# A change to a kernel

A Trainium2 kernel in raw Bass. Each change is traced through the code before it is run; then its result is given, and at the end why.

## The kernel

This version passes the check below. Parts that the changes do not touch are left out, as marked.

~~~python
from contextlib import ExitStack
import concourse.bass as bass
from concourse import mybir
F32 = mybir.dt.float32
F32R = mybir.dt.float32r
BF16 = mybir.dt.bfloat16
F16 = mybir.dt.float16
I32 = mybir.dt.int32
ALU = mybir.AluOpType
ACT = mybir.ActivationFunctionType
AX_X = mybir.AxisListType.X
P = 128
WINDOW = 48
GC = 4
# ... lines 15 to 18 left out
STAGES = 4
COUNT_HOTS = 3
SEG_RING = 1024
ACT_HOTS = 3
POOL_REL = ((0,),)
DENSE = 0.43
ROW_PAIRS = 2
HALF, HALVES = 2, 3
RING0, RING = 4, 4
SG = 4
DW = 3
CHUNK_W = 16
HTILE = 4
ATILES = 2
EARLY = 10
COUNT_BUFS = 4
# ... lines 35 to 41 left out
def gnn_program(nc, x, src, dst, typ, rel, msg_w, msg_b, upd_w, upd_b, gate_w, gate_b,
                W1l, b1l, W1r, W2l, b2l, W2r, out):
    N, D = x.shape
    E = src.shape[0]
    NREL = rel.shape[0]
# ... lines 47 to 49 left out
    NB = ceil_div(N, P)
# ... lines 51 to 55 left out
    NG = ceil_div(NCH, GC)
    EB = ceil_div(NG * GC, P)
    RK = next(k for k in range(ceil_div(NREL, P), NREL + 1) if NREL % k == 0)
    RP = NREL // RK
    ROUNDS = ceil_div(N, WINDOW)
    WD = max(1, round(DENSE * NG / (SG * DW)))
    G0 = NG - WD * DW * SG
# ... lines 63 to 65 left out
    SGC = SG * GC
    SGW = 8 * ceil_div(int(SGC * P * N / E) + 24, 8)
    HH = ceil_div(NB, 2)
    TPW = ceil_div(NB, HTILE)
    HPW = ceil_div(NB, HALF)
    assert G0 > 0 and DW * SGW <= 512 and HH * CHUNK_W <= 512 and NG <= 508 and NDP <= 512
    AGGW = NB * P + max(WINDOW, WIDE, SGW)
# ... lines 73 to 87 left out
    counts = nc.dram_tensor("edge_counts", (WD * DW, P, NB, SGW), BF16, kind="Internal").ap()
    tables = [nc.dram_tensor(f"table_h{k}", (N, D), F32, kind="Internal").ap() for k in (1, 2, 3)]
    with ExitStack() as ctx:
# ... lines 91 to 96 left out
                   "rel_f": RK * RW, "rel_rest": RK * RW, "idx_f": 2 * NDP}
        arena = sb("arena", [P, max(DH * AGGW, sum(arena_w.values()))])
        agg = arena[:, 0:DH * AGGW].rearrange("p (h n) -> p h n", h=DH)
        pass0_w = {"rows": RING0 * GC * TW, "msg": 2 * GC * (D + SETW), "rel_rows": RING0 * max(map(len, POOL_REL)) * RW,
                   "types_i": 3 * GC * P, "types_h": GC * P}
        made_w = max(GC - len(i) for i in POOL_REL) * P
# ... lines 103 to 111 stand in the diff
        row_w = {"block_rows": max(NB * TW, sum(pass0_w.values()), sum(fast_w.values())), "seg_row": AGGW}
        rows_arena = sb("rows_arena", [P, max(sum(row_w.values()), sum(late_w.values()))])
        assert sum(seg_w.values()) <= rows_arena.shape[1] - row_w["block_rows"]
        x_rows = rows_arena[:, 0:NB * TW].rearrange("p (b f) -> p b f", f=TW)
        node_rows = rows_arena[:, 0:NB * D].rearrange("p (b f) -> p b f", f=D)
        def lent_rows(name, rows=P, widths=pass0_w):
            at = sum(w for n, w in list(widths.items())[:list(widths).index(name)])
            return rows_arena[0:rows, at:at + widths[name]]
        def lent_seg(name, rows=P):
            at = row_w["block_rows"] + sum(w for n, w in list(seg_w.items())[:list(seg_w).index(name)])
            return rows_arena[0:rows, at:at + seg_w[name]]
# ... lines 123 to 128 left out
        base_int = sb("base_int", [1, NG], I32)
# ... lines 130 to 134 left out
        wT = {n: sb(f"wT_{n}", [P, DH, D]) for n in ("msg", "upd")}
        bias = {n: sb(f"bias_{n}", [P, D]) for n in ("msg", "upd", "b1l", "b2l")}
# ... lines 137 to 143 left out
        iota_key = sb("iota_key", [P, NB * CHUNK_W], F16)
# ... lines 145 to 148 left out
        rel_pairs = rel_pairs_all[0:RP, :, :, :]
        type_id = sb("type_id", [RP, RK], F32, pass0)
        type_neg = sb("type_neg", [RP, RK], F32, pass0)
        seg_row = lent_rows("seg_row", SETW, row_w)
        pick = sb("pick", [SETW, 2], F32, pass0)
        setup = ExitStack()
        def lent(name, rows=P):
            at = sum(w for n, w in list(arena_w.items())[:list(arena_w).index(name)])
# ... lines 157 to 163 left out
        check_w = {"iota_key": NB * CHUNK_W, "chunk_out": 2 * NDP, "outside": 2 * NG * GC}
        assert sum(check_w.values()) <= AGGW
        check = lent_rows("seg_row", P, row_w)
# ... lines 167 to 176 left out
        w_raw = {n: w_all[:, i] for i, n in enumerate(("msg", "upd", "W1l", "W1r", "W2l", "W2r"))}
        blades = lent("blades").rearrange("p (a k i) -> p a k i", a=2, k=4)
        rel_sb = lent("rel_sb", RP).rearrange("p (k f) -> p k f", k=RK)
        rel_f = lent("rel_f", RP).rearrange("p (k f) -> p k f", k=RK)
        rel_rest = lent("rel_rest", RP).rearrange("p (k f) -> p k f", k=RK)
        gate_row = sb("gate_row", [RP, D], F32, setup)
        gate_bias = sb("gate_bias", [RP, 1], F32, setup)
        gate = sb("gate", [RP, 4, RK], F32, setup)
        dsrc = sb("dsrc", [P, 3, NB], F32, setup)
        upd_turned = sb("upd_turned", [P, D], F32, setup)
        TS = 7
# ... lines 188 to 218 left out
        s_tab = sem("s_tab")
# ... lines 220 to 222 left out
        batches = [(b, min(TS, NB - b)) for b in range(0, NB, TS)]
        w_order = ["W1l", "W1r", "W2l", "W2r", "msg", "upd"]
# ... lines 225 to 238 left out
        def out_dmas(b0, n):
            full = max(0, min(n, NFULL - b0))
            return (1 if full else 0) + (1 if full < n else 0)
# ... lines 242 to 259 left out
        with nc.Block() as block:
            @block.sync
            def _(sp):
# ... lines 263 to 271 left out
                if NREM:
                    sp.dma_start(x_rows[0:NREM, NB - 1, 0:D], x[NFULL * P:N, :]).then_inc(s_x, 16)
                sp.wait_ge(s_wT_cp, len(plain_names))
                for n in plain_names:
                    sp.dma_start(weights[n][:, :, :], wT[n][:, :, :]).then_inc(s_turned_w, 16)
                sp.wait_ge(s_rel_f, 1)
                sp.dma_start(table_rel.rearrange("(k p) f -> p k f", p=RP), rel_f).then_inc(s_rel_tab, 16)
# ... lines 279 to 285 stand in the diff
                act.dma_start(rel_sb, rel.rearrange("(k p) f -> p k f", p=RP)).then_inc(s_rel, 16)
                act.dma_start(gate_row[:], gate_w[0:1, :].to_broadcast([RP, D])).then_inc(s_rel, 16)
                act.dma_start(gate_bias[:], gate_b.rearrange("(a b) -> a b", a=1).to_broadcast([RP, 1])).then_inc(s_rel, 16)
                for h in range(2):
                    for a, w in enumerate((msg_w, upd_w)):
                        act.dma_start(blades[h * C:(h + 1) * C, a], w.rearrange("k o i -> o k i")).then_inc(s_w, 16)
                for n, w in plain_w.items():
                    act.dma_start(w_raw[n], w.rearrange("(h p) i -> p h i", p=P)).then_inc(s_w, 16)
                for n, v in (("msg", msg_b.rearrange("a c -> (a c)")), ("upd", upd_b.rearrange("a c -> (a c)")), ("b1l", b1l), ("b2l", b2l)):
# ... lines 295 to 321 left out
            def _(pool):
                done = [0]
                def step(ins):
                    done[0] += 1
                    ins.then_inc(s_pool, 1)
                    pool.wait_ge(s_pool, done[0])
# ... lines 328 to 334 left out
                pool.iota(iota_key_f, pattern=[[1, NB * CHUNK_W]], base=0, channel_multiplier=0,
# ... lines 336 to 338 left out
                pool.iota(type_id[:], pattern=[[RP, RK]], base=0, channel_multiplier=1,
# ... lines 340 to 343 left out
                for a, n in enumerate(("msg", "upd")):
# ... lines 345 to 351 left out
                    pool.sem_inc(s_K, 1)
# ... lines 353 to 362 left out
                pool.sem_inc(s_gate_in, 1)
# ... lines 364 to 367 left out
                pool.sem_inc(s_rel_f, 1)
# ... lines 369 to 381 left out
            def _(dve):
                done = [0]
                def step(ins):
                    done[0] += 1
                    ins.then_inc(s_v, 1)
                    dve.wait_ge(s_v, done[0])
# ... lines 388 to 400 left out
                dve.tensor_scalar(idx_bits[:, 0, :], src_idx[:], P - 1, None, ALU.bitwise_and)
# ... lines 402 to 405 left out
                def window_base():
# ... lines 407 to 410 left out
                    dve.sem_inc(s_first_cp, 1)
# ... lines 412 to 435 left out
                    step(dve.scalar_tensor_tensor(out=src_dst_key[:], in0=idx_f[:, 1, :], scalar=float(CHUNK_W),
                                                  in1=from_first, op0=ALU.mult, op1=ALU.add))
                    step(dve.tensor_copy(src_lo[:], idx_f[:, 0, :]))
                    for rows, c0, c1 in real:
                        if c1 > c0:
                            c0, c1 = max(c0, C0) - C0, c1 - C0
                            dve.tensor_scalar(chunk_out[0:rows, 0, c0:c1], from_first[0:rows, c0:c1], 0.0, None, ALU.is_lt)
                            step(dve.tensor_scalar(chunk_out[0:rows, 1, c0:c1], from_first[0:rows, c0:c1],
                                                   float(CHUNK_W - 1), None, ALU.is_gt))
# ... lines 445 to 451 left out
                    step(dve.tensor_scalar(chunk_row[:, 0, 0:ND], outside[0:1, 0, 0:ND], float(SGW - CHUNK_W), None,
# ... lines 453 to 458 left out
                def window_rounds():
# ... lines 460 to 465 left out
                    dve.tensor_copy(base_int[:, :], base0[0:1, :])
# ... lines 467 to 501 left out
                for i, (b0, n) in enumerate(batches):
# ... lines 503 to 508 left out
            def _(pe):
# ... lines 510 to 516 left out
                for i in range(n_hist):
# ... lines 518 to 526 left out
                    if i == at_turn_w:
                        pe.wait_ge(s_w, 16 * n_w_dmas)
                        for j, n in enumerate(w_order):
                            if n in ("msg", "upd"):
                                pe.wait_ge(s_K, 1 if n == "msg" else 2)
# ... lines 532 to 561 left out
        def pass0_tiles():
            return (lent_rows("types_i", RP).bitcast(I32).rearrange("p (r e) -> p r e", r=3),
                    lent_rows("types_h", RP).bitcast(F16).rearrange("p (r e) -> p r e", r=2),
                    lent_rows("msg").rearrange("p (r c f) -> p r c f", r=2, c=GC))
# ... lines 566 to 571 left out
        def edge_pass(k):
# ... lines 573 to 576 left out
            with ExitStack() as tmp, ExitStack() as rctx:
                def lsem(name):
                    return rctx.enter_context(nc.semaphore(f"{name}_{k}"))
                rows = (lent_rows("rows").rearrange("p (r c f) -> p r c f", r=ring, c=GC) if first
# ... lines 581 to 589 left out
                if first:
                    types_i, types_h, msg = pass0_tiles()
                    type_hot = sb("type_hot", [RP, 2, RK, GC * P], F32R, tmp)
# ... lines 593 to 614 left out
                def rows_full(g):
                    return 16 * sum(chunks_of(i) for i in range(g % ring, g + 1, ring))
                seg_bank = [bank[4], bank[5]]
                rounds = nc.values_load(rounds_int[0:1, 0:1], min_val=1, max_val=ROUNDS)
                with nc.Fori(0, rounds) as _round:
                    with nc.Block() as block:
# ... lines 621 to 632 left out
                        def _(sp):
                            if first:
                                sp.wait_ge(s_init, 1)
                                for g in range(NG):
# ... lines 637 to 639 left out
                                    sp.dma_start(types_i[:, g % 3, 0:n],
                                                 typ[g * GC * P:g * GC * P + n].rearrange("(a e) -> a e", a=1)
                                                 .to_broadcast([RP, n])).then_inc(s_types[g % 2], 16)
# ... lines 643 to 650 left out
                        def _(act):
                            if first:
                                for g in range(NG):
# ... lines 654 to 656 left out
                                    act.copy(types_h[:, g % 2, :], types_i[:, g % 3, :]).then_inc(s_types_h, 1)
# ... lines 658 to 665 left out
                        def _(dve):
# ... lines 667 to 670 left out
                            dve.tensor_copy(base_int[:, :], base_cur[0:1, :]).then_inc(s_base, 1)
                            if first:
                                dve.memset(types_i, 0).then_inc(s_init, 1)
                                dve.memset(msg, 0.0).then_inc(s_base, 1)
                                dve.wait_ge(s_base, 3)
                                dve.memset(msg[:, :, :, D + SETW - 1], 1.0).then_inc(s_base, 1)
# ... lines 677 to 693 left out
                            def messages(g):
# ... lines 695 to 697 left out
                                for c in range(chunks_of(g)):
                                    dve.wait_ge(s_rel_mm, GC * g + c + 1)
                                    last = dve.tensor_tensor(msg[:, g % 2, c, 0:D + 1], bank[c][:, 0:D + 1],
# ... lines 701 to 703 left out
                                dve.sem_inc(s_free, 1)
                            def add_window(g):
# ... lines 706 to 708 left out
                                at = dve.value_load(base_int[0:1, g:g + 1], min_val=0, max_val=N - 1)
# ... lines 710 to 746 left out
                        def _(pe):
# ... lines 748 to 760 left out
                            def sums(g):
# ... lines 762 to 769 left out
                                data = msg[:, g % 2] if first else rows[:, g % ring]
# ... lines 771 to 777 left out
                                if not first:
                                    pe.wait_ge(s_seg, g + 1)
                                    pe.sem_inc(s_free, 1)
# ... lines 781 to 813 left out
        def node_stage(k):
            first, final = k == 0, k == 3
            Wl = ("msg", "W1l", "W2l", "W2l")[k]
            dest = out if final else tables[k]
            norm = first or final
            with ExitStack() as tmp:
                def lsem(name):
                    stage_sems.append(tmp.enter_context(nc.semaphore(f"{name}_n{k}")))
                    return stage_sems[-1]
                stage_sems = []
                w_l = wT["msg"] if first else sb(f"w_l{k}", [P, DH, D], F32, tmp)
                if not first:
                    fetch_weight(Wl, w_l, lsem("s_fetched"))
                vec = sb(f"vec{k}", [P, 2, D], F32, tmp)
# ... lines 828 to 843 left out
                with nc.Block() as block:
# ... lines 845 to 898 left out
                    def _(dve):
                        done = [0]
                        def step(ins):
                            track(ins)
                            dve.wait_ge(s_c, done[0])
# ... lines 904 to 918 left out
                        def take(b):
                            dve.wait_ge(s_a, b + 1)
                            ps = bank[b % 2][:, 0:D]
                            if first:
                                if b >= 2:
                                    dve.wait_ge(s_vT, b - 1)
                                step(dve.scalar_tensor_tensor(out=vec[:, b % 2, :], in0=bias["msg"][:, :],
                                                              scalar=s_sum[:, b:b + 1], in1=ps,
                                                              op0=ALU.mult, op1=ALU.add))
                                dve.scalar_tensor_tensor(out=vec[:, b % 2, :], in0=vec[:, b % 2, :],
                                                         scalar=ddst[:, b:b + 1], in1=node_rows[:, b, :],
                                                         op0=ALU.mult, op1=ALU.add).then_inc(s_vec, 1)
                            else:
# ... lines 932 to 934 left out
                                if final:
                                    step(ins)
                                    dve.sem_inc(s_a_free, 1)
# ... lines 938 to 941 left out
                                    dve.sem_inc(s_y, 1)
# ... lines 943 to 945 left out
                        def give(b):
# ... lines 947 to 949 left out
                            dve.sem_inc(s_y, 1)
# ... lines 951 to 955 left out
                        def variance(i):
# ... lines 957 to 959 left out
                            dve.sem_inc(s_var, 1)
# ... lines 961 to 995 left out
                    def _(pe):
# ... lines 997 to 1008 left out
                        def turn(b):
# ... lines 1010 to 1012 left out
                            for h in range(DH):
                                last = pe.transpose(bank[2 + b % 2][:, h * P:(h + 1) * P],
                                                    vec[:, b % 2, h * P:(h + 1) * P], ident[:])
# ... lines 1016 to 1036 left out
        def one_round_layer(k):
            first, final = k == 0, k == 3
            norm = first or final
            ring = RING0 if first else RING
            table = table0 if first else tables[k - 1]
            dest = out if final else tables[k]
            width = TW if first else D
            Wl = ("msg", "W1l", "W2l", "W2l")[k]
# ... lines 1045 to 1051 stand in the diff
                return min(groups, GW * (w + 1)) - 1
            TURN = 3
            HT = 3
            HOTS = MSGS if first else 4
            def turned_at(slot):
                return [w for w in range(windows) if last_quad(w) + TURN == slot]
            last_window, last_dense = [], []
# ... lines 1059 to 1069 left out
            slots = max(start[-1] + (7 if first else 8), groups + TURN)
# ... lines 1071 to 1077 left out
                return [i for i in range(ND if first else 0) if i * 2 * NG // ND == position]
            halves = ((0, HH), (HH, NB))
            def ring_parts(b):
                at = b * P % SEG_RING
                return [at] if at else [0, SEG_RING]
            def half_of(u):
                return u // NB * HPW + u % NB // HALF
# ... lines 1085 to 1091 stand in the diff
                return v // HPW * TPW + v % HPW * HALF // HTILE
            def pool_rel(g):
                return [c for c in POOL_REL[g % len(POOL_REL)] if c < chunks_of(g)] if first else []
            def made_edges(g):
                return min(E, (GC * g + len(pool_rel(g))) * P), min(E, (GC * g + chunks_of(g)) * P)
            made = [(g, c) for g in range(NG) for c in range(chunks_of(g)) if c not in pool_rel(g)] if first else []
            def products(g):
                return sum(chunks_of(i) - len(pool_rel(i)) for i in range(g))
            with ExitStack() as tmp:
                layer_sems = []
                def lsem(name):
                    layer_sems.append(tmp.enter_context(nc.semaphore(f"{name}_f{k}")))
                    return layer_sems[-1]
# ... lines 1105 to 1109 left out
                work = lent_rows("work", P, fast_w if first else late_w).rearrange("p (r f) -> p r f", r=WORK)
                s_rows = [lsem(f"s_rows{i}") for i in range(ring)]
                s_start, s_hot_d, s_seg, s_add, s_free, s_evac, s_turned = (
                    lsem(n) for n in ("s_start", "s_hotd", "s_seg", "s_add", "s_free", "s_evac", "s_turned"))
# ... lines 1114 to 1117 left out
                s_store = [lsem(f"s_store{i}") for i in range(WORK)]
                if first:
                    w_l = wT["msg"]
                    rows = lent_rows("rows", P, fast_w).rearrange("p (r c f) -> p r c f", r=ring, c=GC)
                    rel_rows = (lent_rows("rel_rows", P, fast_w)
                                .rearrange("p (r c f) -> p r c f", r=ring, c=max(map(len, POOL_REL))))
# ... lines 1124 to 1130 stand in the diff
                    vT = lent_seg("vT").rearrange("p (r f) -> p r f", r=2)
                    s_types = [lsem(f"s_types{i}") for i in range(TYPES)]
                    s_types_used, s_type_hot, s_rel_mm, s_msg = (
                        lsem(n) for n in ("s_types_used", "s_typehot", "s_relmm", "s_msg"))
                    lo_hot = sb("flo_hot", [P, COUNT_HOTS, P], BF16, tmp)
                    key_hot = sb("fkey_hot", [P, COUNT_HOTS, NB * CHUNK_W], BF16, tmp)
                    count_most = sb("fcount", [P, COUNT_BUFS - 1, HH, SGW], BF16, tmp)
                    count = [count_most[:, i] for i in range(COUNT_BUFS - 1)]
                    count.append(lent_seg("count_last").bitcast(BF16).rearrange("p (b w) -> p b w", b=HH))
                    for w in range(windows):
                        reached = (dst_below(GW * w) // P) - SEG_RING // P
                        assert reached < 0 or start[order.index(min(reached, NB - 1))] + 1 < last_quad(w) + TURN
                    staged = lent_seg("staged").bitcast(BF16).rearrange("p (r b w) -> p r b w", r=STAGES, b=NB)
                    seg_ring = lent_seg("seg_ring", 2)
# ... lines 1145 to 1150 stand in the diff
                else:
                    rows = lent_rows("rows", P, late_w).rearrange("p (r c f) -> p r c f", r=ring, c=GC)
                    row_pairs = sb(f"row_pairs{k}", [P, ROW_PAIRS, 2, GC, D], F32R, tmp)
                    hot = (rel_pairs_all[:, :, :, :].rearrange("p k a f -> p (k a f)")[:, 0:HOTS * GC * WIDE]
                           .rearrange("p (r c w) -> p r c w", r=HOTS, c=GC))
                    bl = "b1l" if k == 1 else "b2l"
                    Wr = "W1r" if k == 1 else "W2r"
                    w_l, w_r = wT["msg"], wT["upd"]
                    s_weights = lsem("s_weights")
                    hT = type_idx[:, 0:HT * D].bitcast(F32).rearrange("p (r f) -> p r f", r=HT)
                    h_res = lent_rows("h_res", P, late_w).rearrange("p (b f) -> p b f", b=NB)
                    count_tile = (lent_rows("count_tile", P, late_w).bitcast(BF16)
                                  .rearrange("p (t w b c) -> p t w b c", t=ATILES, w=DW, b=HTILE))
                    h_pairs = sb(f"h_pairs{k}", [P, HALVES, 2, HALF, D], F32R, tmp)
                    wide_counts = sb(f"wide_counts{k}", [P, HALVES, DW, HALF, SGW], F32R, tmp)
                    s_h = [lsem(f"s_h{i}") for i in range(ceil_div(NB, HTILE))]
                    s_tile = [lsem(f"s_tile{i}") for i in range(ATILES)]
# ... lines 1168 to 1180 left out
                def rows_full(g):
                    return 16 * sum(chunks_of(i) + len(pool_rel(i)) for i in range(g % ring, g + 1, ring))
                def node_tile(j):
                    return work[:, j % WORK, :]
                def tile_of(u):
                    return u // NB * TPW + u % NB // HTILE
                def batch_dmas(i):
                    return out_dmas(i * HTILE, min(HTILE, NB - i * HTILE))
# ... lines 1189 to 1194 stand in the diff
                            for c in range(chunks_of(g)):
                                col = g * GC + c
                                pool.indirect_dma_start(
                                    out=rows[:, g % ring, c, :], out_offset=None, in_=table[:, :],
                                    in_offset=bass.IndirectOffsetOnAxis(ap=src_idx[:, col:col + 1], axis=0),
                                ).then_inc(s_rows[g % ring], 16)
# ... lines 1201 to 1207 left out
                    def _(sp):
                        def load_types(g):
                            if g >= TYPES:
                                sp.wait_ge(s_types_used, g - TYPES + 1)
                                sp.wait_ge(s_type_last, g - TYPES + 1)
                            lo, hi = made_edges(g)
                            if lo == hi:
                                return
                            sp.dma_start(types_i[:, g % TYPES, 0:hi - lo],
# ... lines 1217 to 1222 stand in the diff
                            of = x if first else tables[0]
                            sp.dma_start(work[0:n, j % WORK, :], of[b * P:b * P + n, :]).then_inc(s_work[j % WORK], 16)
                        def store(j):
                            sp.wait_ge(s_ready, j + 1)
                            n, b = rows_of(j), order[j]
                            sp.dma_start(dest[b * P:b * P + n, :], node_tile(j)[0:n, :]).then_inc(s_store[j % WORK], 16)
                        def load_batch(i):
# ... lines 1230 to 1232 left out
                            if full:
                                sp.dma_start(h_res[:, b:b + full, :],
                                             table[b * P:(b + full) * P, :].rearrange("(b p) f -> p b f", p=P)
                                             ).then_inc(s_h[i], 16)
                            if full < n:
                                sp.dma_start(h_res[0:NREM, b + full, :], table[NFULL * P:N, :]).then_inc(s_h[i], 16)
                        def load_tile(t):
                            if t >= ATILES:
                                sp.wait_ge(s_tile_read, t - ATILES + 1)
                            w, hi = t // TPW, t % TPW * HTILE
                            n = min(HTILE, NB - hi)
                            sp.dma_start(count_tile[:, t % ATILES, :, 0:n, :],
                                         counts[w * DW:(w + 1) * DW, :, hi:hi + n, :].rearrange("s p h c -> p s h c")
                                         ).then_inc(s_tile[t % ATILES], 16)
                        def store_counts(sg):
                            for h, (lo, hi) in enumerate(halves):
                                sp.wait_ge(s_counted, min(ND, (sg + 1) * SGC))
                                buf = (2 * sg + h) % COUNT_BUFS
                                sp.dma_start(counts[sg, :, lo:hi, :], count[buf][:, 0:hi - lo, :]
# ... lines 1252 to 1255 left out
                        sp.wait_ge(s_start, 1)
                        for g in range(min(TYPES + 1, NG) if first else 0):
                            load_types(g)
                        for s in range(slots):
# ... lines 1260 to 1264 left out
                                        store_counts(i // SGC)
                            else:
                                if s == 0:
                                    load_batch(0)
                                    for t in range(ATILES):
                                        load_tile(t)
                                    for i in range(1, len(s_h)):
                                        load_batch(i)
                                for t in range(ATILES, WD * TPW):
                                    if max(half_slot[v] for v in range(len(half_slot)) if tile_of_half(v) == t - ATILES) == s:
                                        load_tile(t)
                            if norm:
                                for j in range(NB):
                                    if max(0, start[j] - 2) == s:
                                        load_work(j)
                            for j in at(s, 6 if first else 7 if norm else 3):
                                store(j)
                        for i in range(min(WORK, NB)):
                            sp.wait_ge(s_store[i], 16 * len(range(i, NB, WORK)))
                        for i in range(COUNT_BUFS if first else 0):
                            sp.wait_ge(s_count_out[i], 16 * len(range(i, 2 * WD * DW, COUNT_BUFS)))
                    @block.scalar
                    def _(act):
                        def type_offs(g):
                            lo, hi = made_edges(g)
                            n = hi - lo
                            if n:
# ... lines 1292 to 1295 left out
                                for kk in range(ACT_HOTS):
                                    last = act.activation(type_off[:, kk, 0:n], types_i[:, g % TYPES, 0:n], ACT.Abs,
                                                          bias=type_neg[:, kk:kk + 1])
                                    last.then_inc(s_type_off, 1)
                                act.wait_ge(s_type_off, ACT_HOTS * (g + 1))
                                act.sem_inc(s_types_used, 1)
                        def type_hots(g):
                            lo, hi = made_edges(g)
                            n = (chunks_of(g) - len(pool_rel(g))) * P
                            if hi > lo:
                                if g >= 2:
                                    act.wait_ge(s_rel_mm, products(g - 1))
                                for kk in range(ACT_HOTS):
                                    last = act.activation(type_hot[:, g % 2, kk, 0:n], type_off[:, kk, 0:n], ACT.Relu,
                                                          bias=ones[0:RP, 0:1], scale=-1.0)
# ... lines 1311 to 1316 left out
                        def half_highs(v):
                            b, n = half_blocks(v)
                            t = tile_of_half(v)
                            if v < HPW:
                                act.wait_ge(s_h[b // HTILE], 16 * batch_dmas(b // HTILE))
                            if v >= HALVES:
                                act.wait_ge(s_half_used, v - HALVES + 1)
                            act.copy(h_pairs[:, v % HALVES, 0, 0:n, :], h_res[:, b:b + n, :]).then_inc(s_half_hi, 1)
                            act.wait_ge(s_tile[t % ATILES], 16 * (t // ATILES + 1))
                            act.copy(wide_counts[:, v % HALVES, :, 0:n, :],
                                     count_tile[:, t % ATILES, :, b % HTILE:b % HTILE + n, :]).then_inc(s_wide, 1)
                            if v == len(half_slot) - 1 or tile_of_half(v + 1) != t:
                                act.wait_ge(s_wide, v + 1)
                                act.sem_inc(s_tile_read, 1)
# ... lines 1331 to 1337 left out
                        def stage_count(i):
                            act.wait_ge(s_count, i + 1)
                            if i >= STAGES:
                                act.wait_ge(s_counted, i - STAGES + 1)
                            for h, (lo, hi) in enumerate(halves):
                                last = act.copy(staged[:, i % STAGES, lo:hi, :].rearrange("p b w -> p (b w)"),
                                                bank[2 + h][:, 0:(hi - lo) * CHUNK_W])
# ... lines 1345 to 1352 left out
                        for s in range(slots):
                            if first:
# ... lines 1355 to 1366 left out
                                        act.wait_ge(s_o, b - 1)
                                    act.copy(vT[:, b % 2, :], vec_bank).then_inc(s_vT_cp, 1)
                                if s + 2 < NG:
                                    type_hots(s + 2)
                                for b in at(s, 1):
                                    act.wait_ge(s_rdeg, b + 1)
# ... lines 1373 to 1378 stand in the diff
                                evacuate(s)
                                for j in z_at(s):
                                    act.wait_ge(s_hT, j + 1)
                                    if j >= HT:
                                        act.wait_ge(s_z, j - HT + 1)
                                    act.copy(hT[:, j % HT, :], turned_h).then_inc(s_hT_cp, 1)
# ... lines 1385 to 1387 left out
                                for v in halves_at(s):
                                    half_highs(v)
# ... lines 1390 to 1392 left out
                    @block.vector
                    def _(dve):
                        done = [0]
                        def track(ins):
                            done[0] += 1
                            ins.then_inc(s_c, 1)
# ... lines 1399 to 1416 stand in the diff
                            dve.tensor_tensor(hot[:, g % HOTS, :, :],
                                              iota_w[:, :].unsqueeze(1).to_broadcast([P, GC, WIDE]),
                                              dst_local[:, g * GC:(g + 1) * GC].unsqueeze(2)
                                              .to_broadcast([P, GC, WIDE]),
                                              ALU.is_equal).then_inc(s_hot_d, 1)
                        def message(g, c):
# ... lines 1423 to 1434 left out
                            dve.tensor_tensor(msg[:, g % MSGS, c, 0:D + 1], relation,
                                              rows[:, g % ring, c, 0:D + 1], ALU.mult).then_inc(s_msg, 1)
                            if c == chunks_of(g) - 1:
                                dve.wait_ge(s_msg, GC * g + c + 1)
                                dve.sem_inc(s_free, 1)
                        def type_last(g):
# ... lines 1441 to 1445 left out
                            for kk in range(ACT_HOTS, RK):
                                last = dve.tensor_scalar(type_hot[:, g % 2, kk, 0:n], types_i[:, g % TYPES, 0:n],
                                                         type_id[:, kk:kk + 1], None, ALU.is_equal)
                            last.then_inc(s_type_last, 1)
                        def add_window(w):
                            at_col = dve.value_load(base_int[0:1, GW * w:GW * w + 1], min_val=0, max_val=N - 1)
# ... lines 1452 to 1454 left out
                            if first:
                                at_ring = dve.value_load(ring_at[0:1, GW * w:GW * w + 1], min_val=0, max_val=SEG_RING - 1)
                                dst_row = seg_ring[:, bass.ds(at_ring, WIDE)]
# ... lines 1458 to 1470 left out
                        def count_add(i):
                            q = 2 * (i // SGC)
                            if i % SGC == 0:
                                for h in range(2):
                                    if q + h >= COUNT_BUFS:
                                        buf = (q + h) % COUNT_BUFS
                                        dve.wait_ge(s_count_out[buf], 16 * ((q + h) // COUNT_BUFS))
                                        dve.tensor_scalar(count[buf], count[buf], float(P * GC), None,
                                                          ALU.is_gt).then_inc(s_zeroed, 1)
                            zeroed = max(0, q + 2 - COUNT_BUFS)
                            if i % SGC == 0 and zeroed:
                                dve.wait_ge(s_zeroed, zeroed)
                            at_col = dve.value_load(chunk_at[0:1, i:i + 1], min_val=0, max_val=SGW - CHUNK_W)
# ... lines 1484 to 1486 left out
                            for h, (lo, hi) in enumerate(halves):
                                cols = count[(q + h) % COUNT_BUFS][:, 0:hi - lo, bass.ds(at_col, CHUNK_W)]
                                last = dve.tensor_tensor(cols, cols, staged[:, i % STAGES, lo:hi, :], ALU.add)
# ... lines 1490 to 1495 left out
                        def half_lows(v):
                            b, n = half_blocks(v)
                            dve.wait_ge(s_half_hi, v + 1)
                            dve.tensor_tensor(h_pairs[:, v % HALVES, 1, 0:n, :], h_res[:, b:b + n, :],
                                              h_pairs[:, v % HALVES, 0, 0:n, :].bitcast(F32),
                                              ALU.subtract).then_inc(s_half_lo, 1)
                        def add_dense(w):
                            dve.wait_ge(s_half_used, (w + 1) * HPW)
                            if windows_now[0]:
                                dve.wait_ge(s_add, windows_now[0])
                            for q in range(DW):
                                g = G0 + SG * (DW * w + q)
                                at_col = dve.value_load(base_int[0:1, g:g + 1], min_val=0, max_val=N - 1)
                                for h in range(DH):
                                    cols = agg[:, h, bass.ds(at_col, SGW)]
                                    last = dve.tensor_tensor(cols, cols, bank[2 + h][:, q * SGW:(q + 1) * SGW], ALU.add)
                                    track(last)
                                dve.wait_ge(s_c, done[0])
                            dve.sem_inc(s_dense_added, 1)
# ... lines 1515 to 1519 left out
                        def clear(b):
                            dve.memset(agg[:, :, b * P:(b + 1) * P], 0.0)
                            for at in ring_parts(b) if first else []:
                                dve.memset(seg_ring[:, at:at + P], 0.0)
                        def take(b):
                            dve.wait_ge(s_a, b + 1)
                            ps = sum_bank(b)[:, 0:D]
                            if first:
# ... lines 1528 to 1531 left out
                                step(dve.scalar_tensor_tensor(out=vec[:, b % 2, :], in0=bias["msg"][:, :],
                                                              scalar=s_sum[:, b:b + 1], in1=ps,
                                                              op0=ALU.mult, op1=ALU.add))
                                dve.scalar_tensor_tensor(out=vec[:, b % 2, :], in0=vec[:, b % 2, :],
                                                         scalar=ddst[:, b:b + 1], in1=node_tile(b),
                                                         op0=ALU.mult, op1=ALU.add).then_inc(s_take, 1)
                            else:
# ... lines 1539 to 1549 left out
                                dve.sem_inc(s_take, 1)
                                if final:
                                    step(dve.tensor_tensor(node_tile(b), node_tile(b), bias[bl][:, :], ALU.add))
                                dve.sem_inc(s_y, 1)
                            if not final:
                                clear(order[b])
                        def give(b):
# ... lines 1557 to 1559 left out
                            dve.sem_inc(s_y, 1)
                            step(dve.tensor_tensor(y, y, bias["upd"][:, :], ALU.add))
                        def moments(b):
                            step(dve.bn_stats(stats[:, b % 2, :], node_tile(b)))
                            step(dve.bn_aggr(mv[:, b, :], stats[:, b % 2, :]))
                            step(dve.tensor_scalar(mv[:, b, 1:2], mv[:, b, 1:2], LN_EPS, None, ALU.add))
                            dve.reciprocal(rstd[:, 0, b:b + 1], mv[:, b, 1:2]).then_inc(s_var, 1)
                        def normalise(b):
                            dve.wait_ge(s_std, b + 1)
# ... lines 1569 to 1579 stand in the diff
                        windows_now = [0]
                        for s in range(slots):
                            if first:
                                if s < NG:
                                    message(s, 0)
                                for b in at(s, 1):
                                    degrees(b)
# ... lines 1587 to 1611 left out
                            else:
                                if s in added_slot:
                                    add_dense(added_slot.index(s))
                                if s + 1 < groups:
                                    row_lows(s + 1)
                                if s + HOTS - 1 < groups:
                                    window_hots(s + HOTS - 1)
                                for v in halves_at(s):
                                    half_lows(v)
# ... lines 1621 to 1632 left out
                    def _(pe):
# ... lines 1634 to 1652 left out
                        def sums(g):
# ... lines 1654 to 1658 left out
                            if first:
                                pe.wait_ge(s_msg, GC * g + n)
                                for c in range(n):
                                    last = pe.matmul(seg_bank[w % 2][:, 0:sum_cols], hot[:, g % HOTS, c, :],
                                                     msg[:, g % MSGS, c, 0:sum_cols], start=(g % GW == 0 and c == 0),
# ... lines 1664 to 1686 left out
                        def count_product(i):
# ... lines 1688 to 1690 left out
                            for h, (lo, hi) in enumerate(halves):
                                last = pe.matmul(bank[2 + h][:, 0:(hi - lo) * CHUNK_W], lo_hot[:, i % COUNT_HOTS, :],
                                                 key_hot[:, i % COUNT_HOTS, lo * CHUNK_W:hi * CHUNK_W], start=True, stop=True)
                            last.then_inc(s_count, 1)
                        def dense_unit(u):
                            w, b, v = u // NB, u % NB, half_of(u)
                            if b % HALF == 0:
                                pe.wait_ge(s_half_lo, v + 1)
                                pe.wait_ge(s_wide, v + 1)
                            if b == 0 and w:
                                pe.wait_ge(s_dense_added, w)
                            for h in range(DH):
                                for part in range(2):
                                    last = pe.matmul(bank[2 + h][:, 0:DW * SGW],
                                                     h_pairs[:, v % HALVES, part, b % HALF, h * P:(h + 1) * P],
                                                     wide_counts[:, v % HALVES, :, b % HALF, :],
                                                     start=(b == 0 and part == 0), stop=(b == NB - 1 and part == 1))
                            if b == NB - 1 or b % HALF == HALF - 1:
                                last.then_inc(s_half_used, 1)
                        def z_turn(j):
# ... lines 1711 to 1714 left out
                            for h in range(DH):
                                last = pe.transpose(turned_h[:, h * P:(h + 1) * P],
                                                    h_res[:, order[j], h * P:(h + 1) * P], ident[:])
# ... lines 1718 to 1726 left out
                        def product(j, windows_turned):
# ... lines 1728 to 1734 left out
                            if first:
# ... lines 1736 to 1740 left out
                                for at in parts:
                                    pe.matmul(pick_bank, seg_ring[:, at:at + P], ident[0:2, 0:2],
# ... lines 1743 to 1751 left out
                        def turn(b):
                            pe.wait_ge(s_take, b + 1)
                            for h in range(DH):
                                last = pe.transpose(vec_bank[:, h * P:(h + 1) * P],
                                                    vec[:, b % 2, h * P:(h + 1) * P], ident[:])
                            last.then_inc(s_vT, 1)
                        def update(b):
                            pe.wait_ge(s_vT_cp, b + 1)
                            for h in range(DH):
                                last = pe.matmul(vec_bank, vT[:, b % 2, h * P:(h + 1) * P],
# ... lines 1762 to 1767 stand in the diff
                                    relation(s, 0)
                                for i in counts_at(2 * s):
                                    count_product(i)
                                if s < NG:
                                    relation(s, 1)
                                for w in turned_at(s):
# ... lines 1774 to 1788 left out
                            else:
# ... lines 1790 to 1793 left out
                                if s < groups:
                                    sums(s)
                                for u in range(units):
                                    if unit_slot[u] == s:
                                        dense_unit(u)
# ... lines 1799 to 1829 left out
~~~

## The check

Each version is built for the chip and then run in the instruction-level simulator with its race detector on. The run must end, and the outputs must be finite and agree with the reference within bounds. A version can fail by a data race, a semaphore race, a deadlock, NaN or inf, wrong values, a read of memory that it has not written, or a refusal by the build. The simulator fills memory that was never written with NaN and refuses most reads of bytes that still belong to an earlier tile.

## Change 1, to the kernel above

~~~diff
--- before.py
+++ after.py
@@ -103,9 +103,10 @@
         WORK0 = 4
         fast_w = {"rows": RING0 * GC * TW, "rel_rows": RING0 * max(map(len, POOL_REL)) * RW,
                   "msg": MSGS * GC * (D + 2), "hot": MSGS * GC * WIDE,
-                  "type_off": ACT_HOTS * made_w // 2, "vec": 2 * D, "work": WORK0 * D}
+                  "vec": 2 * D, "work": WORK0 * D}
         seg_w = {"seg_ring": SEG_RING + WIDE, "types_i": TYPES * made_w, "vT": 2 * D,
-                 "staged": STAGES * NB * CHUNK_W // 2, "count_last": HH * SGW // 2}
+                 "staged": STAGES * NB * CHUNK_W // 2, "count_last": HH * SGW // 2,
+                 "type_off": ACT_HOTS * made_w // 2}
         WORK1 = 5
         late_w = {"h_res": NB * D, "rows": RING * GC * D, "work": WORK1 * D,
                   "count_tile": ATILES * DW * HTILE * SGW // 2}
@@ -279,7 +280,6 @@
                 for i, (b, n) in enumerate(batches):
                     sp.wait_ge(s_scaled, i + 1)
                     rows_out(sp, table0[:, :], x_rows[:, b:b + n], b, n, s_tab)
-                sp.wait_ge(s_tab, 16 * sum(out_dmas(*i) for i in batches))
                 sp.wait_ge(s_turned_w, 16 * len(plain_names))
             @block.scalar
             def _(act):
@@ -1045,7 +1045,9 @@
             WORK = WORK0 if first else WORK1
             groups = NG if first else G0
             units = 0 if first else WD * NB
-            unit_slot = [3 + u * (groups - 3 - EARLY - (WD - 1)) // units + u // NB for u in range(units)]
+            BEFORE = 8
+            unit_slot = [-1 if u < BEFORE else 1 + (u - BEFORE) * (groups - 1 - EARLY - (WD - 1)) // (units - BEFORE) + u // NB
+                         for u in range(units)]
             added_slot = [unit_slot[NB * (w + 1) - 1] + 1 for w in range(0 if first else WD)]
             windows = ceil_div(groups, GW)
             def last_quad(w):
@@ -1085,7 +1087,7 @@
             def half_blocks(v):
                 b = v % HPW * HALF
                 return b, min(HALF, NB - b)
-            half_slot = [max(0, min(unit_slot[u] for u in range(units) if half_of(u) == v) - 1) for v in range(0 if first else WD * HPW)]
+            half_slot = [max(-1, min(unit_slot[u] for u in range(units) if half_of(u) == v) - 1) for v in range(0 if first else WD * HPW)]
             def halves_at(slot):
                 return [v for v in range(len(half_slot)) if half_slot[v] == slot]
             def tile_of_half(v):
@@ -1124,7 +1126,7 @@
                     msg = lent_rows("msg", P, fast_w).rearrange("p (r c f) -> p r c f", r=MSGS, c=GC)
                     hot = lent_rows("hot", P, fast_w).rearrange("p (r c w) -> p r c w", r=MSGS, c=GC)
                     types_i = lent_seg("types_i", RP).bitcast(I32).rearrange("p (r e) -> p r e", r=TYPES)
-                    type_off = lent_rows("type_off", RP, fast_w).bitcast(F16).rearrange("p (k e) -> p k e", k=ACT_HOTS)
+                    type_off = lent_seg("type_off", RP).bitcast(F16).rearrange("p (k e) -> p k e", k=ACT_HOTS)
                     type_hot = sb("ftype_hot", [RP, 2, RK, made_w], F32R, tmp)
                     s_type_off = lsem("s_type_off")
                     vec = lent_rows("vec", P, fast_w).rearrange("p (r f) -> p r f", r=2)
@@ -1145,6 +1147,7 @@
                     ring_at = base_cur[0:1, :].bitcast(I32)
                     s_count_hot, s_count, s_staged, s_counted, s_zeroed, s_type_last = (
                         lsem(n) for n in ("s_count_hot", "s_count", "s_staged", "s_counted", "s_zeroed", "s_type_last"))
+                    s_work_clear = lsem("s_work_clear")
                     s_count_out = [lsem(f"s_count_out{i}") for i in range(COUNT_BUFS)]
                     s_rdeg, s_ddst, s_vT, s_vT_cp, s_o = (
                         lsem(n) for n in ("s_rdeg", "s_ddst", "s_vT", "s_vTcp", "s_o"))
@@ -1189,6 +1192,8 @@
                 with nc.Block() as block:
                     @block.gpsimd
                     def _(pool):
+                        if first:
+                            pool.wait_ge(s_tab, 16 * sum(out_dmas(*i) for i in batches))
                         for g in range(groups):
                             if g >= ring:
                                 pool.wait_ge(s_free if first else s_row_lo, g - ring + 1)
@@ -1217,6 +1222,8 @@
                                          typ[lo:hi].rearrange("(a e) -> a e", a=1)
                                          .to_broadcast([RP, hi - lo])).then_inc(s_types[g % TYPES], 16)
                         def load_work(j):
+                            if first and j == 0:
+                                sp.wait_ge(s_work_clear, 1)
                             if j >= WORK:
                                 sp.wait_ge(s_store[j % WORK], 16 * (j // WORK))
                             n, b = rows_of(j), order[j]
@@ -1373,6 +1380,8 @@
                                     act.activation(ddst[:, b:b + 1], rdeg[:, b:b + 1], ACT.Sqrt).then_inc(s_ddst, 1)
                             if not first:
                                 if s == 0:
+                                    for v in halves_at(-1):
+                                        half_highs(v)
                                     row_highs(0)
                                 if s + 1 < groups:
                                     row_highs(s + 1)
@@ -1399,18 +1408,6 @@
                         def step(ins):
                             track(ins)
                             dve.wait_ge(s_c, done[0])
-                        if first:
-                            dve.memset(types_i, 0)
-                            step(dve.memset(msg, 0.0))
-                            step(dve.memset(msg[:, :, :, D + 1], 1.0))
-                            step(dve.memset(count_most[:], 0.0))
-                            step(dve.memset(count[COUNT_BUFS - 1], 0.0))
-                            step(dve.memset(seg_ring, 0.0))
-                            step(dve.tensor_scalar(ring_at, base_int[:, :], SEG_RING - 1, None, ALU.bitwise_and))
-                            dve.memset(work[:], 0.0).then_inc(s_start, 1)
-                        else:
-                            step(dve.memset(h_res[:, NB - 1, :], 0.0))
-                            dve.memset(work[:], 0.0).then_inc(s_start, 1)
                         def window_hots(g):
                             if g >= HOTS:
                                 dve.wait_ge(s_seg, g - HOTS + 1)
@@ -1569,11 +1566,25 @@
                             dve.tensor_scalar(node_tile(b), node_tile(b), mv[:, b, 0:1], rstd[:, 1, b:b + 1],
                                               ALU.subtract, ALU.mult).then_inc(s_ready, 1)
                         if first:
+                            dve.memset(types_i, 0).then_inc(s_start, 1)
                             for i in counts_at(0) + counts_at(1):
                                 count_hots(i)
                             for g in range(min(2, NG)):
                                 type_last(g)
+                            dve.memset(seg_ring, 0.0)
+                            dve.memset(count[COUNT_BUFS - 1], 0.0)
+                            dve.memset(count_most[:], 0.0)
+                            step(dve.tensor_scalar(ring_at, base_int[:, :], SEG_RING - 1, None, ALU.bitwise_and))
+                            dve.wait_ge(s_tab, 16 * sum(out_dmas(*i) for i in batches))
+                            dve.memset(work[:], 0.0)
+                            step(dve.memset(msg[:, :, :, D + 1], 1.0))
+                            dve.sem_inc(s_work_clear, 1)
                         else:
+                            step(dve.memset(h_res[:, NB - 1, :], 0.0))
+                            dve.memset(work[:], 0.0).then_inc(s_start, 1)
+                        if not first:
+                            for v in halves_at(-1):
+                                half_lows(v)
                             for g in range(min(HOTS - 1, groups)):
                                 window_hots(g)
                             row_lows(0)
@@ -1762,6 +1773,9 @@
                                                  wT["upd"][:, h, :], start=(h == 0), stop=(h == DH - 1))
                             last.then_inc(s_o, 1)
                         windows_turned, picked = 0, 0
+                        for u in range(units):
+                            if unit_slot[u] < 0:
+                                dense_unit(u)
                         for s in range(slots):
                             if first:
                                 if s < NG:
~~~

### Trace

1. The hunks, in the order of the diff.
 - `fast_w` / `seg_w`: `type_off` leaves the part of `rows_arena` under `block_rows` and becomes the last entry of `seg_w`.
 - Setup `sp`: the wait on `s_tab` at the end of the block is removed.
 - `unit_slot`: `BEFORE = 8`, so units 0 to 7 get slot -1 and the rest are spread from slot 1.
 - `half_slot`: the floor moves from 0 to -1.
 - `type_off` is taken with `lent_seg`.
 - `s_work_clear` is a new semaphore of layer 0.
 - `pool` waits on `s_tab` in layer 0.
 - `load_work(0)` waits on `s_work_clear`.
 - `act` runs `half_highs` for slot -1 at `s == 0`.
 - `dve`: the opening memsets are removed and come back later in another order, without `memset(msg, 0.0)`. `half_lows` for slot -1 is added.
 - `pe`: `dense_unit(u)` for slot -1 runs before the slot loop (banks 2 and 3).

2. `type_off` and space. `POOL_REL = ((0,),)` and `GC = 4` give `made_w = 3*128 = 384`, so the entry is 3*384//2 = 576 words. The assert `sum(seg_w.values()) <= rows_arena.shape[1] - row_w["block_rows"]` guards it. N, D and TYPES are not printed, so the total cannot be formed. The assert stays open, with a growth of 2304 bytes per partition. The fp16 bitcast remains legal, with element steps inside dim 0's row.

3. The moved `s_tab` wait. The stores to `table0` read `x_rows`, which is `rows_arena[:, 0:NB*TW]`. Can layer 0 write there while they still run? The gathers into `rows` and `rel_rows` come from `pool`, behind `pool.wait_ge(s_tab, 16 * sum(...))`, the same count as the removed wait. `work` and `msg` are cleared by `dve` after its own `s_tab` wait. `hot` and `vec` are written by `dve` in the slot loop, later still. `load_work(0)` waits for `s_work_clear`, and later j follow it on `sp`. `type_off`, `types_i`, `staged`, `vT`, `seg_ring` and `count_last` all start at `row_w["block_rows"]`, which is at least `NB*TW`. The early `count_hots` writes `lo_hot` and `key_hot`, and `type_last` writes `type_hot`; these are separate `sb` tiles. Reading `table0` in `one_round_layer(0)` is ordered by the same `pool` wait. For `one_round_layer(0)` this closes. Whether a clear of `s_tab` lies between the blocks is in lines left out.

4. `memset(msg, 0.0)` is gone. Are there columns of `msg` nobody writes? `message` writes `msg[:, g % MSGS, c, 0:D + 1]`, columns 0 to D, on all partitions. `dve.memset(msg[:, :, :, D + 1], 1.0)` writes the last of the `D + 2` columns. `sums` reads only `for c in range(n)` after `s_msg >= GC*g + n`. Every column read has a writer.

5. The order of the layer 0 preamble. `memset(types_i).then_inc(s_start)` precedes `sp.wait_ge(s_start, 1)` and `load_types`. `load_types(TYPES)` needs `s_types_used >= 1` from `act` and `s_type_last >= 1` from the `type_last(0)` on `dve`; that one runs before `dve` waits on `s_tab`, whose stores were issued in setup. No circle shows. The three memsets of `seg_ring` and the counts precede `step(dve.tensor_scalar(ring_at...))`; the Trainium skill's VectorE and PSUM pages call this queue strict FIFO and give the held and drain rules, and the wait on `s_c` follows the later instruction. The final `step` also precedes `sem_inc(s_work_clear)`, so `work` is clear when `sp` loads it.

6. The dense schedule in a late layer. `HALF = 2`, so units 0 to 7 belong to halves v = 0 to 3 if NB is at least 8. `half_slot` for v = 0 to 3 is `max(-1, -1 - 1) = -1`. Unit 8 has slot 1 + 0 = 1, so v = 4 has `half_slot` 0. The last unit stays below `groups - 10` as before, because the quotient is below `groups - 1 - EARLY - (WD - 1)`.

7. Slot -1 with three half buffers. Does v = 3 block? On `act`, v = 0, 1, 2 pass; v = 3 waits `s_half_used >= 1`. On `dve`, `half_lows(0)` needs `s_half_hi >= 1` and gives `s_half_lo = 1`. On `pe`, units 0 and 1 need `s_half_lo >= 1` and `s_wide >= 1`, and unit 1 increments `s_half_used`. `act` then goes on with v = 3, `dve` with `half_lows(3)`, and `pe` with units 6 and 7. The early passes meet their waits one after another, and `s_half_used` reaches 4.

8. Tiles of the counts. `HTILE = 4`, so halves 0 and 1 use tile 0, halves 2 and 3 tile 1, halves 4 and 5 tile 2. `ATILES = 2`: `sp` loads tiles 0 and 1 at `s == 0`, which serves slot -1. At v = 1 and v = 3 `act` raises `s_tile_read` to 1 and 2. Who loads tile 2? The only remaining caller is
 `for t in range(ATILES, WD * TPW): if max(half_slot[v] for v in range(len(half_slot)) if tile_of_half(v) == t - ATILES) == s: load_tile(t)`.
 For t = 2 the maximum is over v = 0, 1, that is -1. The loop is `for s in range(slots)`, from 0 up. The comparison -1 == s is never true, so `load_tile(2)` is never emitted. For t = 3 the maximum over v = 2, 3 is also -1, so tile 3 is lost too. The diff does not alter this line.

9. The consequence. In slot 0 `act` runs `half_highs(4)`: `s_half_used >= 2` is met, `h_pairs` is copied, then `act.wait_ge(s_tile[0], 16 * (2 // 2 + 1))`, that is 32. `s_tile[0]` stands at 16 from tile 0. The next load into slot 0 of `count_tile` would be t = 4, gated by `sp.wait_ge(s_tile_read, 3)`. `s_tile_read` becomes 3 only after `act` finishes tile 2 (v = 5). `act` waits for `sp` and `sp` for `act`; tile 4's load could not satisfy it first. `dve` then stops at `half_lows(4)` only if `act` had not reached it, and `pe` stops at unit 8 on `s_wide >= 5`.

10. Could the sizes avoid it? It needs `WD * TPW <= 2`, for example NB at most 8 with WD = 1. The 1024-column `SEG_RING`, used as a ring over node columns, and the test `reached < 0 or ...` on blocks beyond it point to N above 1024, so NB above 8 and TPW at least 3. Tile 2 then exists.

11. PSUM for the early units. They start banks 2 and 3 with `start=(b == 0 and part == 0)`, and each later unit adds. Layer 0's count products used these banks in an earlier block. Other users before slot 3 in a late layer are not visible in the printed lines; the same accumulation already spanned most slots.

12. Weighing. The moved waits of `one_round_layer(0)` close on the printed lines. The space assert is open but small. The missing `load_tile(2)` is certain on every schedule in layer 1: `act` waits for 32 on `s_tile[0]`, which no instruction can bring about. The forecast is a deadlock in the first late layer.

Verdict before the run: it deadlocks (chance of passing: 3 in 100).

### Result

The version deadlocked.

~~~text
DeadlockException: Deadlock detected!
simulate(): machine quiescent with 34 timeline(s) still parked — deadlock:
  core 0 I-34894: parked on SemWait { wait: SyncWait { sync_type: semaphore, id: 232, ant_name: Some("s_row_lo_f1"), wait_mode: sem_ge_imm, wait_value: Some(3), wait_reg: None }, receive_overhead_ns: 8 }
  core 0 I-36291: parked on SemWait { wait: SyncWait { sync_type: semaphore, id: 236, ant_name: Some("s_tile_read_f1"), wait_mode: sem_ge_imm, wait_value: Some(3), wait_reg: None }, receive_overhead_ns: 0 }
  core 0 I-36598: parked on SemWait { wait: SyncWait { sync_type: semaphore, id: 226, ant_name: Some("s_tile0_f1"), wait_mode: sem_ge_imm, wait_value: Some(32), wait_reg: None }, receive_overhead_ns: 8 }
  core 0 I-38185: parked on SemWait { wait: SyncWait { sync_type: semaphore, id: 233, ant_name: Some("s_half_hi_f1"), wait_mode: sem_ge_imm, wait_value: Some(6), wait_reg: None }, receive_overhead_ns: 7 }
[cut]
~~~

## Trying a fix

Steps 8 and 9 found it: `s_tile0_f1` at 32 is `act` at tile 2, `s_tile_read_f1` at 3 is `load_tile(4)`, `s_half_hi_f1` at 6 is `half_lows(5)`. Tiles 2 and 3 need loads; clamping the printed slot test to 0 supplies both, keeping slot -1.

~~~diff
--- before.py
+++ after.py
@@ -1279,5 +1279,5 @@
                                         load_batch(i)
                                 for t in range(ATILES, WD * TPW):
-                                    if max(half_slot[v] for v in range(len(half_slot)) if tile_of_half(v) == t - ATILES) == s:
+                                    if max([0] + [half_slot[v] for v in range(len(half_slot)) if tile_of_half(v) == t - ATILES]) == s:
                                         load_tile(t)
                             if norm:
~~~

At slot 0 `sp` now issues tiles 2 and 3 after all `load_batch` calls, behind `s_tile_read` 1 and 2. Halves 1 and 3 supply those counts without needing tile 2 or 3. Tile 4 then finds its count of 3 after half 5. Other slots are unchanged. The remaining risk is a fault hidden behind the deadlock, mainly a PSUM user of banks 2 and 3 in left-out lines; passing is likely. Chance of passing: 83 in 100.

The patched version passed the check.

The run confirms the cause: the floor in the load test lets layer 1 and the later layers end, and the patched version was not run on a chip. The patch cures the fault. It brings back the loads of tiles 2 and 3, with the waits on `s_tile_read` that `load_tile` makes, and gives up no part of the change, since units 0 to 7 keep slot -1. The forecast's risk over banks 2 and 3 rested on left-out lines; the pass settles it for the simulator only.

## Why change 1 failed

A wait for a count is met only if increments that do not stand behind that same wait reach the count. The rule follows from the printed waits and loads. Before the change, `unit_slot` began at 3, so each `half_slot` lay within `for s in range(slots)` and each tile load was emitted. A chip would wait for ever as well, since the load of tile 2 is in no engine's program (not run).

The trace in hindsight. The forecast was right, by the right cause; step 8 decided it and step 9 gave the waits of 32 and 3.

Step 3: "all start at `row_w["block_rows"]`": only `seg_ring`, the first entry, does; the others start above it. Step 3 also says that `work` and `msg` are cleared after the `s_tab` wait: `work` is, but of `msg` only column `D + 1` is set there, to 1.0, as step 4 says.

Step 5: "VectorE and PSUM pages call this queue strict FIFO": the strict FIFO comes from the PSUM page, and the held and drain rules from the VectorE page.

Step 9 leaves open where `dve` stops ("stops at `half_lows(4)` only if `act` had not reached it"): `act` makes copy 4 before its tile wait, so `dve` passes `half_lows(4)` and stops at `half_lows(5)`.

Step 10 inferred NB from `SEG_RING`; the wait of 32 in the message settles that tile 2 exists. The space assert of step 2 is settled, since the program was built.

To carry over. When a change adds a slot value below the loop's first slot, check every line that compares a slot derived from it with the loop variable, on each engine, and not only the engines given a new prologue.
